# Expert feed-forward layer: split operands moved from float32r pairs to scaled fp16 pairs

A Trainium2 kernel in raw Bass, reviewed for correctness before it was run.

## The reference

~~~python
import numpy as np
import jax
import jax.numpy as jnp
def _softmax(x, axis=-1):
    return jax.nn.softmax(x, axis=axis)
def _gelu(x):
    return jax.nn.gelu(x, approximate=True)
def _silu(x):
    return jax.nn.silu(x)
def _sigmoid(x):
    return jax.nn.sigmoid(x)
def _layernorm(x, axis=-1, eps=1e-05):
    m = jnp.mean(x, axis=axis, keepdims=True)
    v = jnp.var(x, axis=axis, keepdims=True)
    return (x - m) / jnp.sqrt(v + eps)
def _scatter_add(tgt, idx, src, axis=0):
    return tgt.at[idx].add(src)
def _segment_sum(src, seg, n):
    return jax.ops.segment_sum(src, seg, n)
kernel_name = 'mk_gps_d1_gnn_r8_34b063'
def setup_inputs(seed: int=0):
    np.random.seed(seed)
    _w = jnp.asarray
    def _rec_inputs():
        import jax
        import jax.numpy as jnp
        _gk = jax.random.key(seed)
        x = -0.0002117 + 1 * jax.random.normal(jax.random.fold_in(_gk, 1), (6250, 256), jnp.float32)
        _s = jax.random.randint(jax.random.fold_in(_gk, 2), (100000,), 0, 6250, jnp.int32)
        _d = jax.random.randint(jax.random.fold_in(_gk, 3), (100000,), 0, 6250, jnp.int32)
        _loop = jnp.arange(6250, dtype=jnp.int32)
        src = jnp.concatenate([_s, _d, _loop])
        dst = jnp.concatenate([_d, _s, _loop])
        _o = jnp.argsort(dst, stable=True)
        src = src[_o]
        dst = dst[_o]
        return (x, src, dst)
    x, src, dst = _rec_inputs()
    def _L0_gnn_setup():
        import jax, jax.numpy as jnp
        import numpy as np
        N_NODES = 12500
        N_EDGES = 400000
        IN_FEAT = 256
        OUT_FEAT = 256
        EPS = 1e-12
        key = jax.random.key(seed)
        k1, k2, k3, k4, k5 = jax.random.split(key, 5)
        x = jax.random.normal(k1, (N_NODES, IN_FEAT), dtype=jnp.float32)
        W = jax.random.normal(k2, (IN_FEAT, OUT_FEAT), dtype=jnp.float32) / np.sqrt(IN_FEAT)
        b = jax.random.normal(k3, (OUT_FEAT,), dtype=jnp.float32) * 0.01
        src = jax.random.randint(k4, (N_EDGES,), 0, N_NODES, dtype=jnp.int32)
        dst = jax.random.randint(k5, (N_EDGES,), 0, N_NODES, dtype=jnp.int32)
        return {'x': x, 'W': W, 'b': b, 'src': src, 'dst': dst}
    _L0_gnn_all = _L0_gnn_setup()
    _L0_gnn_in = {k: v for k, v in _L0_gnn_all.items() if k in ('W', 'b')}
    del _L0_gnn_all
    def _L0_mix_setup():
        import jax, jax.numpy as jnp
        import numpy as np
        HEADS, DIM_HEAD = (8, 64)
        EPS = 1e-05
        def instance_norm(t):
            mu = jnp.mean(t, axis=-1, keepdims=True)
            var = jnp.mean((t - mu) ** 2, axis=-1, keepdims=True)
            return (t - mu) * jax.lax.rsqrt(var + EPS)
        key = jax.random.key(seed)
        k1, k2, k3, k4 = jax.random.split(key, 4)
        B, N, D = (8, 1024, 256)
        inner = HEADS * DIM_HEAD
        x = jax.random.normal(k1, (B, N, D), jnp.float32)
        w_qkv = jax.random.normal(k2, (3 * inner, D), jnp.float32) / np.sqrt(D).astype(np.float32)
        w_out = jax.random.normal(k3, (D, inner), jnp.float32) / np.sqrt(inner).astype(np.float32)
        b_out = 0.01 * jax.random.normal(k4, (D,), jnp.float32)
        return {'x': x, 'w_qkv': w_qkv, 'w_out': w_out, 'b_out': b_out}
    _L0_mix_all = _L0_mix_setup()
    _L0_mix_in = {k: v for k, v in _L0_mix_all.items() if k in ('w_qkv', 'w_out', 'b_out')}
    del _L0_mix_all
    def _L0_ffn_setup():
        import math
        import jax, jax.numpy as jnp
        import numpy as np
        CAPACITY_FACTOR = 1.25
        key = jax.random.key(seed)
        ks = jax.random.split(key, 5)
        B, L, D, F, E = (8, 1024, 256, 1024, 8)
        h = jax.random.normal(ks[0], (B, L, D), dtype=jnp.float32)
        gate_w = jax.random.normal(ks[1], (D, E), dtype=jnp.float32) * 0.02
        gate_b = jnp.zeros((E,), dtype=jnp.float32)
        w1 = jax.random.normal(ks[2], (E, D, F), dtype=jnp.float32) * (1.0 / math.sqrt(D))
        b1 = jnp.zeros((E, F), dtype=jnp.float32)
        w2 = jax.random.normal(ks[3], (E, F, D), dtype=jnp.float32) * (1.0 / math.sqrt(F))
        b2 = jnp.zeros((E, D), dtype=jnp.float32)
        return {'h': h, 'gate_w': gate_w, 'gate_b': gate_b, 'w1': w1, 'b1': b1, 'w2': w2, 'b2': b2}
    _L0_ffn_all = _L0_ffn_setup()
    _L0_ffn_in = {k: v for k, v in _L0_ffn_all.items() if k in ('gate_w', 'gate_b', 'w1', 'b1', 'w2', 'b2')}
    del _L0_ffn_all
    return {'x': x, 'src': src, 'dst': dst, 'L0_gnn_W': _L0_gnn_in['W'], 'L0_gnn_b': _L0_gnn_in['b'], 'L0_mix_w_qkv': _L0_mix_in['w_qkv'], 'L0_mix_w_out': _L0_mix_in['w_out'], 'L0_mix_b_out': _L0_mix_in['b_out'], 'L0_ffn_gate_w': _L0_ffn_in['gate_w'], 'L0_ffn_gate_b': _L0_ffn_in['gate_b'], 'L0_ffn_w1': _L0_ffn_in['w1'], 'L0_ffn_b1': _L0_ffn_in['b1'], 'L0_ffn_w2': _L0_ffn_in['w2'], 'L0_ffn_b2': _L0_ffn_in['b2']}
def reference(x, src, dst, L0_gnn_W, L0_gnn_b, L0_mix_w_qkv, L0_mix_w_out, L0_mix_b_out, L0_ffn_gate_w, L0_ffn_gate_b, L0_ffn_w1, L0_ffn_b1, L0_ffn_w2, L0_ffn_b2):
    import jax
    import jax.numpy as jnp
    def _L0_gnn_ref(x, W, b, src, dst):
        import jax, jax.numpy as jnp
        import numpy as np
        N_NODES = 12500
        N_EDGES = 400000
        IN_FEAT = 256
        OUT_FEAT = 256
        EPS = 1e-12
        N = x.shape[0]
        ones = jnp.ones(src.shape[0], dtype=x.dtype)
        deg_out = jnp.maximum(jax.ops.segment_sum(ones, src, num_segments=N), 1.0)
        deg_in = jnp.maximum(jax.ops.segment_sum(ones, dst, num_segments=N), 1.0)
        h = x * jax.lax.rsqrt(deg_out)[:, None]
        agg = jax.ops.segment_sum(h[src], dst, num_segments=N)
        h = agg * jax.lax.rsqrt(deg_in)[:, None]
        h = h @ W + b
        h = jax.nn.relu(h)
        nrm = jnp.maximum(jnp.linalg.norm(h, axis=1, keepdims=True), EPS)
        return h / nrm
    def _L0_mix_ref(x, w_qkv, w_out, b_out):
        import jax, jax.numpy as jnp
        import numpy as np
        HEADS, DIM_HEAD = (8, 64)
        EPS = 1e-05
        def instance_norm(t):
            mu = jnp.mean(t, axis=-1, keepdims=True)
            var = jnp.mean((t - mu) ** 2, axis=-1, keepdims=True)
            return (t - mu) * jax.lax.rsqrt(var + EPS)
        B, N, _ = x.shape
        H, Dh = (HEADS, DIM_HEAD)
        qkv = jnp.einsum('bnd,ed->bne', x, w_qkv)
        q, k, v = jnp.split(qkv, 3, axis=-1)
        def to_heads(t):
            return t.reshape(B, N, H, Dh).transpose(0, 2, 1, 3)
        q, k, v = (to_heads(q), to_heads(k), to_heads(v))
        k = instance_norm(k)
        v = instance_norm(v)
        dots = jnp.einsum('bhnd,bhne->bhde', k, v)
        out = jnp.einsum('bhnd,bhde->bhne', q, dots) / N
        out = out.transpose(0, 2, 1, 3).reshape(B, N, H * Dh)
        return jnp.einsum('bne,de->bnd', out, w_out) + b_out
    def _L0_ffn_ref(h, gate_w, gate_b, w1, b1, w2, b2):
        import math
        import jax, jax.numpy as jnp
        import numpy as np
        CAPACITY_FACTOR = 1.25
        B, L, D = h.shape
        E = gate_w.shape[1]
        T = B * L
        C = max(1, math.ceil(CAPACITY_FACTOR * T / E))
        x = h.reshape(T, D)
        logits = x @ gate_w + gate_b
        probs = jax.nn.softmax(logits, axis=-1)
        idx = jnp.argmax(probs, axis=-1)
        prb = jnp.take_along_axis(probs, idx[:, None], axis=1)[:, 0]
        one_hot = jax.nn.one_hot(idx, E, dtype=jnp.float32)
        pos = (jnp.cumsum(one_hot, axis=0) * one_hot).sum(-1).astype(jnp.int32) - 1
        kept = pos < C
        pos_safe = jnp.where(kept, pos, C)
        buf = jnp.zeros((E, C, D), dtype=h.dtype).at[idx, pos_safe].set(x, mode='drop')
        hmid = jax.nn.relu(jnp.einsum('ecd,edf->ecf', buf, w1) + b1[:, None, :])
        ybuf = jnp.einsum('ecf,efd->ecd', hmid, w2) + b2[:, None, :]
        pos_g = jnp.minimum(pos, C - 1)
        y_tok = ybuf[idx, pos_g] * (prb * kept)[:, None]
        y = y_tok.reshape(B, L, D)
        y = jnp.nan_to_num(y, nan=0.0, posinf=10000.0, neginf=-10000.0)
        return y
    xn = _layernorm(x, axis=-1)
    x = x + _L0_gnn_ref(xn, L0_gnn_W, L0_gnn_b, src, dst) + _L0_mix_ref(xn[None], L0_mix_w_qkv, L0_mix_w_out, L0_mix_b_out)[0]
    x = x + _L0_ffn_ref(_layernorm(x, axis=-1)[None], L0_ffn_gate_w, L0_ffn_gate_b, L0_ffn_w1, L0_ffn_b1, L0_ffn_w2, L0_ffn_b2)[0]
    return x
_drawn_inputs = setup_inputs
def setup_inputs(seed=0):
    import zlib
    import numpy as np
    out = dict(_drawn_inputs(seed))
    spreads = {'L0_ffn_gate_b': (0.0, 0.1), 'L0_ffn_b1': (0.0, 0.691), 'L0_ffn_b2': (0.0, 0.488)}
    factors = {'L0_gnn_b': 8.0, 'L0_mix_b_out': 4.807}
    for name, (base, spread) in spreads.items():
        noise = np.random.default_rng([zlib.crc32(name.encode()), seed]).standard_normal(out[name].shape)
        drawn = base * np.exp(spread * noise) if base else spread * noise
        out[name] = jnp.asarray(drawn.astype(out[name].dtype))
    for name, factor in factors.items():
        out[name] = (out[name] * factor).astype(out[name].dtype)
    return out
~~~

## The kernel before

This version passed the check below.

Parts that the change does not touch are left out, as marked.

~~~python
import concourse.bass as bass
import numpy as np
from concourse import mybir
from collections import namedtuple
from contextlib import ExitStack
F32 = mybir.dt.float32
F32R = mybir.dt.float32r
F16 = mybir.dt.float16
BF16 = mybir.dt.bfloat16
I32 = mybir.dt.int32
ALU = mybir.AluOpType
ACT = mybir.ActivationFunctionType
AX = mybir.AxisListType
P = 128
N = 6250
D = 256
DC = D // P
E = 206250
NB = -(-N // P)
NPAD = NB * P
LAST = N - (NB - 1) * P
EP = -(-E // P)
TAIL = E - (P - 1) * EP
HT = 32
NBE = NB + NB % 2
LOW = 64
HIGH = NPAD // LOW
HS = -(-EP // HT)
NT = HS * HT
HBUF = 2
HFIRST = 4
HLEAD = 1
ROW = 125
NROW = E // ROW
SC = 15
SP_ = NROW // SC
assert ROW * NROW == E and SC * SP_ == NROW and EP >= TAIL > 0
SLOT = 64
TILES = P // 2
CHUNK = 16
CG = CHUNK // 4
CHUNKS = TILES // CHUNK
GROUP = 4
SLOTS = TILES // GROUP
RING = 4
XMAX = E // SLOT + 1
H = 8
DH = 64
INNER = H * DH
IC = INNER // P
NE = 8
FF = 1024
FC = FF // P
CAP = -(-5 * N // (4 * NE))
CT = -(-CAP // P)
CROWS = CT * P
CLAST = CAP - (CT - 1) * P
CEVEN = -(-CAP // 2) * 2
HSCALE = 2048.0
TOKW = 2 * D
NQ = NB // 2
EPS = 1e-5
KV_C = 22
H_LATE = {KV_C: (21, 22, 23, *range(24, 35)), KV_C + 1: (*range(35, 40), *range(9)), NQ: (9, 10, 11, *range(40, NB))}
H_POOL = range(12, 21)
N_LATE = sum(len(t) for t in H_LATE.values())
H_TILES = 3
N_TILES = N_LATE - len(H_LATE[NQ]) + H_TILES
HPLACES = (0, 2)
assert HFIRST + HBUF + HBUF * KV_C + HLEAD == HS and KV_C + 2 == NQ
assert sorted((*H_POOL, *(t for ts in H_LATE.values() for t in ts))) == [*range(NB)]
assert all(t < 2 * q + 2 for q, ts in H_LATE.items() for t in ts)
G_PAIR, G_FIRST = 5, 3
EB = 7
ROW_PAIR = 3
assert 0 < NB % ROW_PAIR and 2 + NB // ROW_PAIR < KV_C
assert NB % EB == 0
KSTEP = 256.0
ROUTE_STEPS = 11
MIX_STEPS = 6
FIN_STEPS = ROUTE_STEPS + MIX_STEPS + 6
TINY = 1e-30
DG = D + NE
GROUPS = ((0, CT // 2), (CT // 2, CT // 4), (CT // 2 + CT // 4, CT - CT // 2 - CT // 4))
UPS = len(GROUPS) * FC
Y_STEPS = 2
NY = 4
NH = 4
XB = 6
ROWS_LATE = {1: 2, 2: 3}
def build(nc, x, src, dst, gnn_w, gnn_b, w_qkv, w_out, b_out, gate_w, gate_b, w1, b1, w2, b2, out):
    ctx = ExitStack()
    def sb(name, shape, dt=F32):
        return ctx.enter_context(nc.sbuf_tensor(name, shape, dt))
    def sem(name):
        return ctx.enter_context(nc.semaphore(name))
    def dram(name, shape, dt=F32):
        return nc.dram_tensor(name, shape, dt, kind="Internal").ap()
    src_pad = dram("src_pad", (E + SLOT,), I32)
    xnT_rows = dram("xnT_rows", ((NQ + 1) * P, 4 * D), F16)
    tok_rows = dram("tok_rows", (NPAD, TOKW))
    early = ExitStack()
    def room(stack, name, shape, dt=F32):
        return stack.enter_context(nc.sbuf_tensor(name, shape, dt, side="right"))
    reg_a = room(early, "reg_a", [P, NB * D])
    reg_c = room(early, "reg_c", [P, 8832])
    reg_e = room(early, "reg_e", [P, 4448])
    reg_w = room(early, "reg_w", [P, 4096])
    early.close()
    hid_hi, hid_lo = (room(ctx, f"hid_{n}", [P, FC, CROWS], F32R) for n in ("hi", "lo"))
    w1_hi, w1_lo = (room(ctx, f"w1_{n}", [P, DC, FF], F32R) for n in ("hi", "lo"))
    w2_hi, w2_lo = (room(ctx, f"w2_{n}", [P, FC, D], F32R) for n in ("hi", "lo"))
    xT_hi, xT_lo = (room(ctx, f"xT_{n}", [P, DC, CROWS], F32R) for n in ("hi", "lo"))
    y_fine, y_nan = (room(ctx, f"y_{n}", [P, D], I32) for n in ("fine", "nan"))
    reg_b = sb("reg_b", [P, NB * D])
    reg_d = sb("reg_d", [P, 3328])
    xn_all = reg_a[:, 0:NB * D].rearrange("p (t d) -> p t d", t=NB)
    ATN = NB * P // 2
    AT = [reg_a[:, k * ATN:(k + 1) * ATN].bitcast(F16).rearrange("p (h d) -> p h d", h=NB) for k in range(2)]
    HIN, LON = CHUNK * 2 * NB // 2, CHUNK * P // 2
    o = 2 * ATN
    hi_ring = [reg_a[:, o + k * HIN:o + (k + 1) * HIN].bitcast(F16).rearrange("p (t v) -> p t v", t=CHUNK)
               for k in range(RING + 1)]
    o += (RING + 1) * HIN
    assert o <= NB * D
    WN = DC * FF
    h_all = reg_b[:, :].bitcast(F16).rearrange("p (t d) -> p t d", t=NB)
    w1_raw = reg_b[:, 0:WN].rearrange("p (c f) -> p c f", c=DC)
    w2_raw = reg_b[:, WN:2 * WN].rearrange("p (f d) -> p f d", f=FC)
    GXN = CT * TOKW
    gx = [reg_b[:, 2 * WN + k * GXN:2 * WN + (k + 1) * GXN].rearrange("p (c d) -> p c d", c=CT) for k in range(2)]
    dst_rows = reg_b[:, 0:NB * ROW].rearrange("p (b j) -> p b j", b=NB)
    o = NB * ROW
    wkv_sq = reg_b[:, o:o + 1024].bitcast(BF16).rearrange("p (c e) -> p c e", c=DC)
# ... lines 135 to 276 left out
    bank = [ctx.enter_context(nc.psum_tensor(f"bank{k}", [P, 512], F32)) for k in range(8)]
# ... lines 278 to 328 left out
    WKV = {n: i + 1 for i, n in enumerate((
        "sq_set", "n2_ready", "norm_set", "norm_rt"))}
    unit_set, unit_hi, unit_lo = sem("unit_set"), sem("unit_hi"), sem("unit_lo")
    MIX = {n: i + 1 for i, n in enumerate((
# ... lines 333 to 395 left out
    XG = [(0, 4), (4, 20), (24, 24)]
# ... lines 397 to 448 left out
    def last_block(b):
        return fixed(b, NB - 1)
    def h_tiles(q, half):
        first = sum(len(t) for p, t in H_LATE.items() if p < q)
        cut = H_TILES if q == NQ else len(H_LATE[q]) // 2
# ... lines 454 to 486 left out
    def _(sp):
# ... lines 488 to 512 left out
        sp.dma_start(gate_b_bc[:, :], gate_b.rearrange("(a d) -> a d", a=1).to_broadcast([P, NE])).then_inc(b_in, 16)
        def pair_rows(rows, q):
            first, n = q * (2 * P), 2 * P
            if blocks_of(q) == 1:
# ... lines 517 to 555 left out
        def load_w1(e):
            sp.dma_start(w1_raw, w1[ds(e, 1), :, :].rearrange("e (c p) f -> p (e c) f", p=P)).then_inc(w1_in, 16)
        def load_w2(e):
            sp.dma_start(w2_raw, w2[ds(e, 1), :, :].rearrange("e (c p) f -> p (e c) f", p=P)).then_inc(w2_in, 16)
        def load_b2(e, k):
            sp.dma_start(b2_all[k][:, :], b2[ds(e, 1), :].to_broadcast([P, D])).then_inc(b2_in[k], 16)
        sp.wait_ge(agg_done, NB)
        load_w1(0)
# ... lines 564 to 567 left out
        def expert(e, k, more):
            if more:
                if fixed(e, 0):
                    sp.wait_ge(xT_ready, XG2)
                sp.wait_ge(w1_lo_set, e + 1)
                load_w1(e + 1)
                sp.wait_ge(w2_lo_set, e * 2 + 2)
                load_b2(e + 1, 1 - k)
                load_w2(e + 1)
# ... lines 577 to 582 left out
    def _(pool):
# ... lines 584 to 632 left out
        g.tensor_copy(utri16[:, :], utri[:, :]).then_inc(consts, 1)
        g.tensor_scalar(less16[:, :], ident[:, :], -1.0 / HSCALE, None, ALU.mult).then_inc(consts, 1)
        pool.wait_ge(row_set, 1)
        dst_table = dst.rearrange("(n r) -> n r", r=ROW)
# ... lines 637 to 682 left out
        def more(b, rounds):
            def work(r):
# ... lines 685 to 689 left out
                apart(pool)
                g.tensor_scalar(x_next[:, :], x_at[:, :], float(SLOT), float(E), ALU.add, ALU.min).then_inc(x_pool, 1)
                pool.wait_ge(x_pool, r * 3 + 2)
                apart(pool)
# ... lines 694 to 701 left out
        def block_keys(b, k):
# ... lines 703 to 707 left out
            apart(pool)
            g.tensor_scalar(key_off[:, :], iota_k[:, :], key_deg[:, :], 0.0, ALU.subtract, ALU.max).then_inc(key_mask, 1)
            pool.wait_ge(key_mask, b * 2 + 2)
            apart(pool)
            g.tensor_tensor(key_t[k][:, 0, :], key_t[k][:, 0, :], key_off, ALU.add).then_inc(key_set, 1)
        def h_part(tiles):
            for t in tiles:
                left = h_left[:, t % 2, :]
                chain(g.tensor_scalar(left, xn_all[:, t, :], deg_rs[:, t:t + 1], None, ALU.mult))
                chain(g.tensor_copy(h_all[:, t, 0:D], left))
                g.tensor_tensor(h_all[:, t, D:2 * D], left, h_all[:, t, 0:D], ALU.subtract).then_inc(h_pool, 1)
                if t > H_POOL[0]:
                    pool.wait_ge(h_pool, t - H_POOL[0])
# ... lines 721 to 737 left out
        def first(q):
            w = blocks_of(q)
            pool.wait_ge(x_ld, (NQ + 2) * 16 if fixed(q, NQ) else (q + 1) * 16)
            xt = fin_of(q).x[:, 0:w, :]
            g.tensor_tensor(xt, xt, b_out_bc[:, :].unsqueeze(1).to_broadcast([P, w, D]), ALU.add).then_inc(x_added, 1)
            if fixed(q, NQ):
                return
# ... lines 745 to 754 left out
                            ).then_inc(fin_scaled, 2)
        def tail():
            last_rounds = rounds_of(pool, NB - 1)
            first(NQ - 1)
            first(NQ)
            more(NB - 1, last_rounds)
        pool.wait_ge(b_in, 48)
        main_phase(pool, gnn, lambda b, s: None, lambda q, s: first(q), lambda q, s: None, tail)
        pool.wait_ge(agg_done, NB)
        pool.wait_ge(inv_set, 1)
        pool.wait_ge(tok_st, 16 * (NQ + 2))
        pool.wait_ge(out_st, 16 * (NQ + 2))
        def take_list(e, k):
            g.tensor_copy(take_idx[k][:, :], inv_i[:, ds(e * CT, CT)]).then_inc(take_set, 1)
            pool.wait_ge(take_set, e + 1)
            apart(pool)
        def take(k, c, sem_in):
            nc.gpsimd.indirect_dma_start(out=gx[k][:, c, :], out_offset=None, in_=tok_rows[:, :],
                                         in_offset=bass.IndirectOffsetOnAxis(ap=take_idx[k][:, c:c + 1], axis=0),
                                         bounds_check=N - 1, oob_is_err=False).then_inc(sem_in, 16)
        def low_w1(e):
            pool.wait_ge(w1_hi_set, e + 1)
            apart(pool)
            g.tensor_tensor(w1_lo[:, :, :], w1_raw, w1_hi[:, :, :].bitcast(F32), ALU.subtract).then_inc(w1_lo_set, 1)
        for e in range(2):
            take_list(e, e)
            for c in range(CT):
                take(e, c, gx_in[e][c * 2 // CT] if e else gx_first[c // 2])
        def expert(e, k, more):
            loop = not isinstance(e, int)
            if loop or e >= 2:
                for b_ in range(NY):
                    pool.wait_ge(y_st[b_], e * (16 * CT // NY) - 16 * CT // NY)
                apart(pool)
            g.tensor_copy(give_idx[k][:, :], inv_i[:, ds(e * CT, CT)]).then_inc(give_set, 1)
            after = loop or e < NE - 2
            if after:
                if fixed(e, 0):
                    for s_ in gx_first:
                        pool.wait_ge(s_, 32)
                else:
                    for s_ in gx_in[k]:
                        pool.wait_ge(s_, taken(e, k))
                    apart(pool)
                take_list(e + 2, k)
# ... lines 800 to 840 left out
    def _(act):
# ... lines 842 to 847 left out
        act.wait_ge(hi_set, 1)
        a.activation(hi16, hi_i.unsqueeze(2).to_broadcast([P, NT, 2]), ACT.Copy).then_inc(hi_set, 1)
        def weights_out(n):
            act.wait_ge(wT_ready, max(n + 1, 4))
# ... lines 852 to 867 left out
        def ln_vars(q):
# ... lines 869 to 875 left out
            act.wait_ge(ln_act, q * 2 + 2)
            a.activation(ln_sd[:, 0:w], ln_sq[:, 0:w], ACT.Sqrt, bias=eps[:, :], scale=1.0 / D).then_inc(ln_var, 1)
        def ln_rows(q):
            act.wait_ge(ln_bias, q + 1)
# ... lines 880 to 886 left out
        def high_T(q, k):
# ... lines 888 to 890 left out
            a.activation(turned[k][:, 0, 0:w, :], kvT_ps[:, 0:w * D].rearrange("p (m d) -> p m d", m=w), ACT.Copy,
                         scale=HSCALE).then_inc(kvT_out, 1)
        def low_T(q, k):
            w = blocks_of(q)
            act.wait_ge(kvT_ready, q * 2 + 2)
            a.activation(turned[k][:, 1, 0:w, :], kvT_ps[:, 0:w * D].rearrange("p (m d) -> p m d", m=w), ACT.Copy,
                         scale=HSCALE).then_inc(xnT_set, 1)
        def kv_squares(q, m):
            act.wait_ge(kv_ready, 2 if fixed(q, 0) and m == 0 else q * 4 + 2 * m + 1)
# ... lines 900 to 902 left out
            a.activation(sq[:, m, H:2 * H, 0:DH], kv_ps[m][1][:, :].rearrange("p (h d) -> p h d", d=DH), ACT.Square,
                         scale=HSCALE ** -2).then_inc(kv_sq, 1)
        def kv_copies(q, m):
            a.activation(k_sb[:, m, :], kv_ps[m][0][:, :], ACT.Copy, scale=HSCALE ** -2).then_inc(k_out, 1)
            act.wait_ge(hw_ready, q * 2 + m + 1)
            apart(act)
            a.activation(node_rows(q * 2 + m), hw_ps, ACT.Copy).then_inc(hw_out, 1)
        def kv_roots(q, m):
            act.wait_ge(kv_dve, q * 2 + m + 1)
            at = slice(m * 2 * H, (m + 1) * 2 * H)
            a.activation(kv_sd[:, at], kv_var[:, at], ACT.Sqrt, scale=1.0 / DH).then_inc(kv_root, 1)
        def after(q, n):
            return q + n if not isinstance(q, int) or q + n <= NQ else None
        def twice(ps):
            return ps.unsqueeze(3).to_broadcast([P, 2, TILES, 2])
        def key_evac(b, k):
            act.wait_ge(key_ready, b + 1)
            a.activation(kT[k], twice(key_ps), ACT.Copy).then_inc(key_out, 1)
        def row_sums(b, n):
            act.wait_ge(rows_ok, b + n)
            apart(act)
            for j in range(n):
                row = dst_rows[:, ds(b + j, 1), :].rearrange("p a r -> p (a r)")
                a.activation(row, row.bitcast(I32), ACT.Sign, bias=node_2[:, ds(b + j, 1)], scale=-2.0,
                             accum_out=row_less[:, ds(b + j, 1)]).then_inc(sums_set, 1)
        def kv_pair(q, k, rows=0):
            nxt, stat = after(q, 1), after(q, 2)
            kv_squares(q, 0)
# ... lines 931 to 952 left out
        def roots():
            act.wait_ge(deg_set, 1)
            a.activation(deg_sd[:, :], deg[:, :], ACT.Sqrt, scale=HSCALE ** 2).then_inc(deg_rt, 1)
            act.wait_ge(degin_set, 2)
            a.activation(in_sd[:, :], rin[:, :], ACT.Sqrt, scale=HSCALE ** 2).then_inc(deg_rt, 1)
        def h_high(q, half):
            for _, t in h_tiles(q, half):
                act.wait_ge(hw_out, t + 1)
                a.activation(h_all[:, t, 0:D], xn_all[:, t, :], ACT.Copy, scale=deg_rs[:, t:t + 1]).then_inc(h_hi, 1)
        def late_pair(q, k):
            kv_pair(q, k)
# ... lines 964 to 969 left out
        def early_steps():
# ... lines 971 to 993 left out
            act.wait_ge(unit_set, 3)
            a.activation(gw_hl[:, 0], gw_f, ACT.Copy, scale=HSCALE).then_inc(unit_hi, 1)
            ln_means(1)
            ln_vars(1)
# ... lines 998 to 1016 left out
        def agg_evac(b, k):
# ... lines 1018 to 1021 left out
            agg = last_fin.agg if fixed(b, NB - 1) else agg_s
            a.activation(agg[:, k, :], agg_ps[k][:, 0:D], ACT.Copy, scale=rin[:, ds(b, 1)]).then_inc(agg_out, 1)
        def more(b, k, rounds):
            def work(r):
                act.wait_ge(x_keyT, r + 1)
                apart(act)
                a.activation(x_kT, twice(key_ps), ACT.Copy).then_inc(x_keyT_out, 1)
                for s in range(SLOTS):
                    act.wait_ge(x_tile, r * SLOTS + s + 1)
# ... lines 1031 to 1050 left out
        def prepare(b, s):
# ... lines 1052 to 1057 left out
            if (b, s) == (1, 3):
                act.wait_ge(mix_prep, MIX["m_ready"])
                act.wait_ge(w_in2, 32)
                a.activation(mix_f[:, :, 0:D], m_ps[:, :].rearrange("p (c d) -> p c d", c=DC), ACT.Copy)
                a.activation(mix_f[:, :, D:DG], gate_w_sb[:, :, :], ACT.Copy).then_inc(mix_prep, 1)
            if (b, s) == (2, 1):
                act.wait_ge(mix_prep, MIX["mix_max"])
                a.activation(mix_bc[:, :], mix_bc[:, :], ACT.Sqrt).then_inc(mix_prep, 1)
            if (b, s) == (2, 8):
                act.wait_ge(mix_prep, MIX["mix_unit"])
                a.activation(mix_hl[:, 0], mix_f, ACT.Copy, scale=HSCALE).then_inc(mix_prep, 1)
        def first(q, s):
            w, o = blocks_of(q), fin_of(q)
# ... lines 1071 to 1078 left out
            if s == 11:
                act.wait_ge(fin_ss, q + 1)
                a.activation(o.nr[:, 0:w], o.ss[:, 0:w], ACT.Sqrt).then_inc(fin_nr, 1)
        def second(q, s):
            w, o = blocks_of(q), fin_of(q)
            if s == 3:
                act.wait_ge(fin_var, q + 1)
                a.activation(o.sd2[:, 0:w], o.mv[:, 0:w, 1], ACT.Sqrt, bias=eps[:, :]).then_inc(fin_sd2, 1)
            if s == 4:
                act.wait_ge(fin_xn2, q + 1)
                a.activation(o.xn2_hl[:, 0, 0:w, :], o.tok[:, 0:w, 0:D], ACT.Copy, scale=HSCALE).then_inc(fin_xn2_hi, 1)
            if s == 11:
                act.wait_ge(fin_xn2T, q + 1)
                a.activation(o.xn2T[:, :, 0:w, :], o.tp_ps[:, :, 0:w, :], ACT.Copy).then_inc(fin_xn2T_out, 1)
            if s == 15:
                exps(q)
        def exps(q, o=pair_route):
            act.wait_ge(route_d, q + 1)
            a.activation(o.exp, o.diff, ACT.Exp).then_inc(route_exp, 1)
        def high_w1(e):
            act.wait_ge(w1_in, (e + 1) * 16)
            a.activation(w1_hi[:, :, :], w1_raw, ACT.Copy).then_inc(w1_hi_set, 1)
        def tail():
            last_rounds = rounds_of(act, NB - 1)
            agg_evac(NB - 2, 1)
            for s in (8, 9, 11):
                first(NQ - 1, s)
            for s in (3, 4):
                second(NQ - 1, s)
            more(NB - 1, 0, last_rounds)
            agg_evac(NB - 1, 0)
            for s in (8, 9):
                first(NQ, s)
            second(NQ - 1, 11)
            first(NQ, 11)
            for s in (3, 4, 11):
                second(NQ, s)
            high_w1(0)
            exps(NQ - 1, last_route)
        main_phase(act, gnn, prepare, first, second, tail)
        def high_w2(e):
            act.wait_ge(w2_in, (e + 1) * 16)
            a.activation(w2_hi[:, :, :], w2_raw, ACT.Copy).then_inc(w2_hi_set, 1)
        def high_rows(e, ps):
            for p in ps:
                act.wait_ge(xT_ready, e * XG2 + p + 1)
                a.activation(xT_hi[:, :, p * 2 * P:(p + 1) * 2 * P],
                             bank[XB + p % 2][:, :].rearrange("p (c n) -> p c n", c=DC), ACT.Copy).then_inc(xT_hi_set, 1)
        act.sem_inc(hid_full_set, 4)
        act.wait_ge(inv_set, 1)
        act.wait_ge(tok_st, 16 * (NQ + 2))
        act.wait_ge(out_st, 16 * (NQ + 2))
        high_rows(0, (0,))
        high_w2(0)
        high_rows(0, (1,))
        def expert(e, k, more):
            count = filled(e, act)
            def hidden(g):
                at = columns(g)
                w = at.stop - at.start
                for f in range(FC):
                    n = e * UPS + g * FC + f
                    act.wait_ge(hid_lo_set, n + 1)
                    act.wait_ge(up_ready, n + 1)
                    apart(act)
                    a.activation(hid_full[f % NH][:, 0:w], bank[f % 4][:, 0:w], ACT.Relu,
                                 bias=b1_cols[:, ds(e * FC + f, 1)]).then_inc(hid_full_set, 1)
                    act.wait_ge(hid_full_set, n + 5)
                    a.activation(hid_hi[:, f, at], hid_full[f % NH][:, 0:w], ACT.Copy).then_inc(hid_hi_set, 1)
                    if fixed(e, 0) and g == 0 and f in ROWS_LATE:
                        high_rows(0, (ROWS_LATE[f],))
            def scale(g):
                for c in range(GROUPS[g][0], sum(GROUPS[g])):
                    t = e * CT + c
                    w = min(P, CAP - c * P)
                    act.wait_ge(y_read, t + 3)
                    apart(act)
                    a.activation(y_sb[c % 2][0:w, :], y_sum[c % 2][0:w, :], ACT.Copy, scale=slot_prb[0:w, ds(t, 1)]
                                 ).then_inc(y_scaled, 1)
                    if g == 0 and more:
                        high_rows(e + 1, rows_behind(c))
            for g in range(len(GROUPS)):
                if_filled(act, count, g, lambda: hidden(g),
                          ((hid_full_set, e * UPS + (g * FC + 4), FC), (hid_hi_set, e * UPS + g * FC, FC)))
            if more:
                high_w1(e + 1)
            for g, (t0, n) in enumerate(GROUPS):
                if_filled(act, count, g, lambda: scale(g), ((y_scaled, e * CT + t0, n),))
            if more:
                act.wait_ge(down_ready, (e + 1) * CT)
# ... lines 1169 to 1172 left out
    def _(pe):
        t_ = nc.tensor
        def transpose2(out_ps, rows):
            for c in range(DC):
                ins = t_.transpose(out_ps[:, c * P:(c + 1) * P], rows[:, c * P:(c + 1) * P], ident[:, :])
# ... lines 1178 to 1259 left out
        HALVES = ((0, 0), (0, 1), (1, 0))
# ... lines 1261 to 1315 left out
        def degrees():
# ... lines 1317 to 1322 left out
            t_.matmul(end_ps, next_col, edge_0[:, 1:NB + 1], start=False, stop=True).then_inc(end_ready, 1)
        def keys_T(lo, hi):
            for w, of in enumerate((lo, hi)):
                for half in range(2):
# ... lines 1327 to 1513 left out
        def rows_T(e, k, ps):
            for p in ps:
# ... lines 1516 to 1519 left out
                if p >= 2 or not fixed(e, 0):
                    pe.wait_ge(xT_lo_set, e * XG2 + p - 1)
                for i in range(2):
                    for c in range(DC):
# ... lines 1524 to 1526 left out
        def expert(e, k, more):
            pe.wait_ge(w1_lo_set, e + 1)
            pe.wait_ge(inv_set, 2)
            count = filled(e, pe)
            def up(g):
                at = columns(g)
                w = at.stop - at.start
                pe.wait_ge(xT_lo_set, e * XG2 + sum(GROUPS[g]) // 2)
                for f in range(FC):
                    fs = slice(f * P, (f + 1) * P)
                    pe.wait_ge(hid_full_set, e * UPS + g * FC + f + 1)
                    for c in range(DC):
                        t_.matmul(bank[f % 4][:, 0:w], w1_hi[:, c, fs], xT_hi[:, c, at], start=(c == 0), stop=False)
# ... lines 1540 to 1545 left out
            def down(g):
                if g:
                    pe.wait_ge(hid_lo_set, e * UPS + (g + 1) * FC + NH)
                for c in range(GROUPS[g][0], sum(GROUPS[g])):
                    w = min(P, CAP - c * P)
                    at = slice(c * P, c * P + w)
                    pe.wait_ge(y_read, e * CT + c + 1)
                    y_ps = bank[4 + c % 2][0:w, 0:D]
                    for f in range(FC):
                        if g + c == 0:
                            pe.wait_ge(hid_lo_set, e * UPS + f + 1 + NH)
                        t_.matmul(y_ps, hid_hi[:, f, at], w2_hi[:, f, :], start=(f == 0), stop=False)
                        t_.matmul(y_ps, hid_hi[:, f, at], w2_lo[:, f, :], start=False, stop=False)
# ... lines 1559 to 1562 left out
            for g in range(len(GROUPS)):
                if_filled(pe, count, g, lambda: up(g), ((up_ready, e * UPS + g * FC, FC),))
            pe.wait_ge(w2_lo_set, e * 2 + 2)
            for g, (t0, n) in enumerate(GROUPS):
                if_filled(pe, count, g, lambda: down(g), ((down_ready, e * CT + t0, n),))
# ... lines 1568 to 1572 left out
    def _(dve):
# ... lines 1574 to 1604 left out
        def hot(s, k):
            dve.wait_ge(hot_used, s + 1)
            marks(oh_lo[k], iota_v[:, 0:LOW], lo16[:, ds(s * HT, HT), :], ALU.is_equal)
            marks(oh_hi[k], iota_v[:, 0:HIGH], hi16[:, ds(s * HT, HT), :], ALU.is_equal).then_inc(hot_ready, 1)
        def early_steps():
            wkv_heads = wkv_f.rearrange("p c (h d) -> p c h d", d=DH)
            for s in range(HFIRST + HLEAD):
# ... lines 1612 to 1626 left out
                if s == 3:
# ... lines 1628 to 1634 left out
                    for h in range(2):
                        dve.wait_ge(unit_hi, h + 1)
                        v_.scalar_tensor_tensor(wkv_hl[:, 1, :, head_cols(h)], wkv_f[:, :, head_cols(h)], HSCALE,
                                                wkv_hl[:, 0, :, head_cols(h)], ALU.mult, ALU.subtract).then_inc(unit_lo, 1)
                    v_.tensor_scalar(kv_eps, kv_eps, EPS * DH, None, ALU.mult)
                    link(v_.reciprocal(gw_inv, norm_bc[:, :]))
# ... lines 1641 to 1654 left out
        def variances(q, m):
            at = slice(m * 2 * H, (m + 1) * 2 * H)
            dve.wait_ge(kv_sq, q * 2 + m + 1)
            v_.tensor_reduce(out=kv_var[:, at], in_=sq[:, m, :, :], op=ALU.add, axis=AX.X).then_inc(kv_dve, 1)
        def scaled_v(q, m):
            at = slice(m * 2 * H, (m + 1) * 2 * H)
# ... lines 1661 to 1698 left out
        def block_ends():
            dve.wait_ge(end_ready, 1)
            v_.tensor_tensor(deg_in[:, :], end_ps, edge_0[:, 0:NB], ALU.subtract).then_inc(degin_set, 1)
            dve.wait_ge(degin_set, 1)
            v_.tensor_scalar(rin[:, :], deg_in[:, :], 1.0, None, ALU.max).then_inc(degin_set, 1)
            v_.tensor_scalar(deg_k[:, :], deg_in[:, :], KSTEP, -KSTEP / 2, ALU.mult, ALU.add).then_inc(degin_set, 1)
        def key_halves(b):
            apart(dve)
# ... lines 1707 to 1709 left out
        def rounds():
# ... lines 1711 to 1713 left out
            link(v_.tensor_scalar(most_i[:, :], most_i[:, :], SLOT.bit_length() - 1, None, ALU.logical_shift_right))
            v_.tensor_scalar(more_r[:, :], most_i[:, :], -1.0, 0.0, ALU.add, ALU.max).then_inc(more_set, 1)
        def degrees(k):
            if k == 0:
# ... lines 1718 to 1742 left out
        def late_pair(q, _):
# ... lines 1744 to 1762 left out
            if q == NQ:
# ... lines 1764 to 1766 left out
                h_low(q, 1)
        def h_low(q, half):
            for n, t in h_tiles(q, half):
                dve.wait_ge(h_hi, n + 1)
                v_.scalar_tensor_tensor(h_all[:, t, D:2 * D], xn_all[:, t, :], deg_rs[:, t:t + 1], h_all[:, t, 0:D],
                                        ALU.mult, ALU.subtract).then_inc(h_lo, 1)
        def mix_input():
            dve.wait_ge(dots_done, NB + 2)
# ... lines 1775 to 1887 left out
        def last_scaled():
            dve.wait_ge(agg_out, NB + 2)
            gs = last_fin.g[:, 0, :]
            link(v_.tensor_tensor(gs, last_fin.agg[:, 0, :], norm_bc[:, :], ALU.mult))
            v_.tensor_tensor(gs, gs, gnn_b_bc[:, :], ALU.add).then_inc(fin_scaled, 2)
        def second(q, c):
            w, o = blocks_of(q), fin_of(q)
# ... lines 1895 to 1902 left out
            if c == 1:
                dve.wait_ge(fin_xn2_hi, q + 1)
                v_.scalar_tensor_tensor(o.xn2_hl[:, 1, 0:w, :], o.tok[:, 0:w, 0:D], HSCALE, o.xn2_hl[:, 0, 0:w, :],
                                        ALU.mult, ALU.subtract).then_inc(fin_xn2_lo, 1)
            if c == 3:
                dve.wait_ge(fin_gate, q + 1)
                choose(q, q)
                assert n[0] == FIN_STEPS, n
        def choose(p, q, w=2, o=pair_route):
# ... lines 1912 to 1916 left out
            step(v_.tensor_reduce(out=top, in_=logits, op=ALU.max, axis=AX.X), q)
            v_.tensor_tensor(diff, logits, top.unsqueeze(2).to_broadcast([P, w, NE]), ALU.subtract).then_inc(route_d, 1)
            dve.wait_ge(route_d, p + 1)
            step(v_.scalar_tensor_tensor(eq, diff, 0.0, wide(rev_8[:, :]), ALU.is_equal, ALU.mult), q)
# ... lines 1921 to 1926 left out
        def add_slots(p):
            dve.wait_ge(inv_added, p + 1)
            dve.wait_ge(slot_used, p + 2)
            v_.tensor_tensor(inv_acc[:, :], inv_acc[:, :], inv_ps, ALU.add).then_inc(inv_added, 1)
        def route(p, q, w=2, o=pair_route):
            pos, drop, base, place, slot = o.pos, o.drop, o.base, o.place, o.slot
# ... lines 1933 to 1972 left out
            choose(NQ - 1, NQ, 3, last_route)
            route(NQ - 1, NQ, 3, last_route)
            add_slots(NQ - 1)
        main_phase(dve, gnn, prepare, first, second, tail)
        dve.wait_ge(inv_added, NQ + 1)
        n_inv = [0]
        def chain(ins):
            n_inv[0] += 1
            ins.then_inc(inv_dve, 1)
            dve.wait_ge(inv_dve, n_inv[0])
        in_slot = inv_acc[:, 0:NE * CT]
        chain(v_.tensor_scalar(inv_m[:, :], in_slot, 0.0, float(2 * N), ALU.is_equal, ALU.mult))
        v_.scalar_tensor_tensor(inv_i[:, :], in_slot, -1.0, inv_m[:, :], ALU.add, ALU.add).then_inc(inv_set, 1)
        v_.tensor_copy(slot_prb[:, :], inv_acc[:, NE * CT:2 * NE * CT])
        v_.tensor_copy(tokens[:, :], total_ps[0:1, :]).then_inc(inv_set, 1)
        for k in range(NY):
            chain(v_.memset(y_out[k], 0.0))
        def low_rows(e, ps):
            for p in ps:
                at = slice(p * 2 * P, (p + 1) * 2 * P)
                dve.wait_ge(xT_hi_set, e * XG2 + p + 1)
                v_.tensor_tensor(xT_lo[:, :, at], bank[XB + p % 2][:, :].rearrange("p (c n) -> p c n", c=DC),
                                 xT_hi[:, :, at].bitcast(F32), ALU.subtract).then_inc(xT_lo_set, 1)
        dve.sem_inc(hid_lo_set, NH)
        dve.sem_inc(y_read, 2)
        low_rows(0, (0,))
        dve.wait_ge(w1_hi_set, 1)
        v_.tensor_tensor(w1_lo[:, :, :], w1_raw, w1_hi[:, :, :].bitcast(F32), ALU.subtract).then_inc(w1_lo_set, 1)
        low_rows(0, (1,))
        def expert(e, k, more):
            count = filled(e, dve)
            def low_hidden(g):
                at = columns(g)
                for f in range(FC):
                    dve.wait_ge(hid_hi_set, e * UPS + g * FC + f + 1)
                    v_.tensor_tensor(hid_lo[:, f, at], hid_full[f % NH][:, 0:at.stop - at.start],
                                     hid_hi[:, f, at].bitcast(F32), ALU.subtract).then_inc(hid_lo_set, 1)
                    if fixed(e, 0) and g == 0 and f in ROWS_LATE:
                        low_rows(0, (ROWS_LATE[f],))
                    if g == 0 and f in (1, 3):
                        half = slice((f // 2) * (FC // 2), (f // 2 + 1) * (FC // 2))
                        dve.wait_ge(w2_hi_set, e + 1)
                        v_.tensor_tensor(w2_lo[:, half, :], w2_raw[:, half, :], w2_hi[:, half, :].bitcast(F32),
                                         ALU.subtract).then_inc(w2_lo_set, 1)
            def fix(c):
                t = e * CT + c
                w = min(P, CAP - c * P)
                m = [0]
                def step(ins):
                    m[0] += 1
                    ins.then_inc(y_dve, 1)
                    dve.wait_ge(y_dve, t * Y_STEPS + m[0])
                if c or not isinstance(e, int) or e > 0:
                    dve.wait_ge(y_fixed, t)
                dve.wait_ge(y_scaled, t + 1)
                apart(dve)
                y, z = y_sb[c % 2][0:w, :], y_out[c % NY][0:w, :]
                fine, nan = y_fine[0:w, :], y_nan[0:w, :]
                v_.tensor_scalar(fine, y, 0.0, 0.0, ALU.mult, ALU.is_equal)
                v_.tensor_tensor(nan, y, y, ALU.not_equal)
                if c >= NY or not isinstance(e, int) or e > 0:
                    dve.wait_ge(y_st[c % NY], e * (16 * CT // NY) + c // NY * 16)
                    apart(dve)
                step(v_.tensor_scalar(z, y, 1e4, -1e4, ALU.min, ALU.max))
                apart(dve)
                step(v_.copy_predicated(z, fine, y))
                apart(dve)
                v_.copy_predicated(z, nan, zeros32[0:w, :]).then_inc(y_fixed, 1)
                if not more:
                    dve.wait_ge(y_fixed, t + 1)
                    v_.tensor_tensor(z, z, gx[k][0:w, c, D:2 * D], ALU.add).then_inc(y_ready, 1)
            def rows(g):
                t0, n = GROUPS[g]
                for c in range(t0, t0 + n + 1):
                    if c < t0 + n:
                        t = e * CT + c
                        w = min(P, CAP - c * P)
                        dve.wait_ge(down_ready, t + 1)
                        v_.tensor_tensor(y_sum[c % 2][0:w, :], bank[4 + c % 2][0:w, 0:D], b2_all[k][0:w, :], ALU.add
                                         ).then_inc(y_read, 1)
                    if c > t0:
                        fix(c - 1)
                    if g == 0 and more:
                        low_rows(e + 1, rows_behind(c))
            for g in range(len(GROUPS)):
                if_filled(dve, count, g, lambda: low_hidden(g), ((hid_lo_set, e * UPS + (g * FC + NH), FC),))
            dve.wait_ge(b2_in[k], (e // 2 + 1) * 16 if isinstance(e, int) else (e - k + 2) * 8)
            for g, (t0, n) in enumerate(GROUPS):
                if_filled(dve, count, g, lambda: rows(g), (
                    (y_read, e * CT + (t0 + 2), n), (y_dve, (e * CT + t0) * Y_STEPS, n * Y_STEPS),
                    (y_fixed, e * CT + t0, n)))
        each_expert(dve, expert)
_INS = ['x', 'src', 'dst', 'L0_gnn_W', 'L0_gnn_b', 'L0_mix_w_qkv', 'L0_mix_w_out', 'L0_mix_b_out',
        'L0_ffn_gate_w', 'L0_ffn_gate_b', 'L0_ffn_w1', 'L0_ffn_b1', 'L0_ffn_w2', 'L0_ffn_b2']
def kernel(**inputs):
    import numpy as _np
    import concourse.bacc as _bacc
    from concourse.bass_utils import run_bass_kernel_spmd as _run
    nc = _bacc.Bacc("TRN2", target_bir_lowering=False, num_devices=1)
    arrays, args = {}, []
    for name in _INS:
        a = _np.ascontiguousarray(inputs[name])
        arrays[f"in_{name}"] = a
        args.append(nc.dram_tensor(f"in_{name}", a.shape, mybir.dt.from_np(a.dtype), kind="ExternalInput").ap())
    args.append(nc.dram_tensor("out_0", (N, D), F32, kind="ExternalOutput").ap())
# ... lines 2078 to 2081 left out
~~~

## The change

The expert matmuls read their operands as fp16 high and low halves instead of float32r pairs, so that they run at 16-bit matmul speed while three products still give close to fp32 accuracy. Tokens and both weight matrices are scaled by `HSCALE` and hidden activations by `MSCALE`, which keeps the low halves in fp16's useful range. The scales are undone in the Relu's `scale` and in the evacuation that adds `b2`. The buffers keep their old footprint, and each row uses its first half.

~~~diff
--- before.py
+++ after.py
@@ -3,9 +3,8 @@
 from concourse import mybir
 from collections import namedtuple
 from contextlib import ExitStack
 F32 = mybir.dt.float32
-F32R = mybir.dt.float32r
 F16 = mybir.dt.float16
 BF16 = mybir.dt.bfloat16
 I32 = mybir.dt.int32
 ALU = mybir.AluOpType
@@ -56,8 +55,9 @@
 CROWS = CT * P
 CLAST = CAP - (CT - 1) * P
 CEVEN = -(-CAP // 2) * 2
 HSCALE = 2048.0
+MSCALE = 32.0
 TOKW = 2 * D
 NQ = NB // 2
 EPS = 1e-5
 KV_C = 22
@@ -106,12 +106,14 @@
     reg_c = room(early, "reg_c", [P, 8832])
     reg_e = room(early, "reg_e", [P, 4448])
     reg_w = room(early, "reg_w", [P, 4096])
     early.close()
-    hid_hi, hid_lo = (room(ctx, f"hid_{n}", [P, FC, CROWS], F32R) for n in ("hi", "lo"))
-    w1_hi, w1_lo = (room(ctx, f"w1_{n}", [P, DC, FF], F32R) for n in ("hi", "lo"))
-    w2_hi, w2_lo = (room(ctx, f"w2_{n}", [P, FC, D], F32R) for n in ("hi", "lo"))
-    xT_hi, xT_lo = (room(ctx, f"xT_{n}", [P, DC, CROWS], F32R) for n in ("hi", "lo"))
+    def half_room(name, rows, n):
+        return room(ctx, name, [P, rows, n])[:, :, :].bitcast(F16)[:, :, 0:n]
+    hid_hi, hid_lo = (half_room(f"hid_{n}", FC, CROWS) for n in ("hi", "lo"))
+    w1_hi, w1_lo = (half_room(f"w1_{n}", DC, FF) for n in ("hi", "lo"))
+    w2_hi, w2_lo = (half_room(f"w2_{n}", FC, D) for n in ("hi", "lo"))
+    xT_hi, xT_lo = (half_room(f"xT_{n}", DC, CROWS) for n in ("hi", "lo"))
     y_fine, y_nan = (room(ctx, f"y_{n}", [P, D], I32) for n in ("fine", "nan"))
     reg_b = sb("reg_b", [P, NB * D])
     reg_d = sb("reg_d", [P, 3328])
     xn_all = reg_a[:, 0:NB * D].rearrange("p (t d) -> p t d", t=NB)
@@ -772,11 +774,11 @@
             nc.gpsimd.indirect_dma_start(out=gx[k][:, c, :], out_offset=None, in_=tok_rows[:, :],
                                          in_offset=bass.IndirectOffsetOnAxis(ap=take_idx[k][:, c:c + 1], axis=0),
                                          bounds_check=N - 1, oob_is_err=False).then_inc(sem_in, 16)
         def low_w1(e):
-            pool.wait_ge(w1_hi_set, e + 1)
+            pool.wait_ge(w1_hi_set, e * 2 + 2)
             apart(pool)
-            g.tensor_tensor(w1_lo[:, :, :], w1_raw, w1_hi[:, :, :].bitcast(F32), ALU.subtract).then_inc(w1_lo_set, 1)
+            g.tensor_tensor(w1_lo[:, :, :], w1_raw, w1_hi[:, :, :], ALU.subtract).then_inc(w1_lo_set, 1)
         for e in range(2):
             take_list(e, e)
             for c in range(CT):
                 take(e, c, gx_in[e][c * 2 // CT] if e else gx_first[c // 2])
@@ -1096,8 +1098,10 @@
             act.wait_ge(route_d, q + 1)
             a.activation(o.exp, o.diff, ACT.Exp).then_inc(route_exp, 1)
         def high_w1(e):
             act.wait_ge(w1_in, (e + 1) * 16)
+            a.activation(w1_raw, w1_raw, ACT.Copy, scale=HSCALE).then_inc(w1_hi_set, 1)
+            act.wait_ge(w1_hi_set, e * 2 + 1)
             a.activation(w1_hi[:, :, :], w1_raw, ACT.Copy).then_inc(w1_hi_set, 1)
         def tail():
             last_rounds = rounds_of(act, NB - 1)
             agg_evac(NB - 2, 1)
@@ -1117,14 +1121,14 @@
             exps(NQ - 1, last_route)
         main_phase(act, gnn, prepare, first, second, tail)
         def high_w2(e):
             act.wait_ge(w2_in, (e + 1) * 16)
-            a.activation(w2_hi[:, :, :], w2_raw, ACT.Copy).then_inc(w2_hi_set, 1)
+            a.activation(w2_hi[:, :, :], w2_raw, ACT.Copy, scale=HSCALE).then_inc(w2_hi_set, 1)
         def high_rows(e, ps):
             for p in ps:
                 act.wait_ge(xT_ready, e * XG2 + p + 1)
                 a.activation(xT_hi[:, :, p * 2 * P:(p + 1) * 2 * P],
-                             bank[XB + p % 2][:, :].rearrange("p (c n) -> p c n", c=DC), ACT.Copy).then_inc(xT_hi_set, 1)
+                             bank[XB + p % 2][:, :].rearrange("p (c n) -> p c n", c=DC), ACT.Copy, scale=HSCALE).then_inc(xT_hi_set, 1)
         act.sem_inc(hid_full_set, 4)
         act.wait_ge(inv_set, 1)
         act.wait_ge(tok_st, 16 * (NQ + 2))
         act.wait_ge(out_st, 16 * (NQ + 2))
@@ -1141,11 +1145,11 @@
                     act.wait_ge(hid_lo_set, n + 1)
                     act.wait_ge(up_ready, n + 1)
                     apart(act)
                     a.activation(hid_full[f % NH][:, 0:w], bank[f % 4][:, 0:w], ACT.Relu,
-                                 bias=b1_cols[:, ds(e * FC + f, 1)]).then_inc(hid_full_set, 1)
+                                 bias=b1_cols[:, ds(e * FC + f, 1)], scale=HSCALE ** -2).then_inc(hid_full_set, 1)
                     act.wait_ge(hid_full_set, n + 5)
-                    a.activation(hid_hi[:, f, at], hid_full[f % NH][:, 0:w], ACT.Copy).then_inc(hid_hi_set, 1)
+                    a.activation(hid_hi[:, f, at], hid_full[f % NH][:, 0:w], ACT.Copy, scale=MSCALE).then_inc(hid_hi_set, 1)
                     if fixed(e, 0) and g == 0 and f in ROWS_LATE:
                         high_rows(0, (ROWS_LATE[f],))
             def scale(g):
                 for c in range(GROUPS[g][0], sum(GROUPS[g])):
@@ -1990,31 +1994,31 @@
         def low_rows(e, ps):
             for p in ps:
                 at = slice(p * 2 * P, (p + 1) * 2 * P)
                 dve.wait_ge(xT_hi_set, e * XG2 + p + 1)
-                v_.tensor_tensor(xT_lo[:, :, at], bank[XB + p % 2][:, :].rearrange("p (c n) -> p c n", c=DC),
-                                 xT_hi[:, :, at].bitcast(F32), ALU.subtract).then_inc(xT_lo_set, 1)
+                v_.scalar_tensor_tensor(xT_lo[:, :, at], bank[XB + p % 2][:, :].rearrange("p (c n) -> p c n", c=DC),
+                                        HSCALE, xT_hi[:, :, at], ALU.mult, ALU.subtract).then_inc(xT_lo_set, 1)
         dve.sem_inc(hid_lo_set, NH)
         dve.sem_inc(y_read, 2)
         low_rows(0, (0,))
-        dve.wait_ge(w1_hi_set, 1)
-        v_.tensor_tensor(w1_lo[:, :, :], w1_raw, w1_hi[:, :, :].bitcast(F32), ALU.subtract).then_inc(w1_lo_set, 1)
+        dve.wait_ge(w1_hi_set, 2)
+        v_.tensor_tensor(w1_lo[:, :, :], w1_raw, w1_hi[:, :, :], ALU.subtract).then_inc(w1_lo_set, 1)
         low_rows(0, (1,))
         def expert(e, k, more):
             count = filled(e, dve)
             def low_hidden(g):
                 at = columns(g)
                 for f in range(FC):
                     dve.wait_ge(hid_hi_set, e * UPS + g * FC + f + 1)
-                    v_.tensor_tensor(hid_lo[:, f, at], hid_full[f % NH][:, 0:at.stop - at.start],
-                                     hid_hi[:, f, at].bitcast(F32), ALU.subtract).then_inc(hid_lo_set, 1)
+                    v_.scalar_tensor_tensor(hid_lo[:, f, at], hid_full[f % NH][:, 0:at.stop - at.start], MSCALE,
+                                            hid_hi[:, f, at], ALU.mult, ALU.subtract).then_inc(hid_lo_set, 1)
                     if fixed(e, 0) and g == 0 and f in ROWS_LATE:
                         low_rows(0, (ROWS_LATE[f],))
                     if g == 0 and f in (1, 3):
                         half = slice((f // 2) * (FC // 2), (f // 2 + 1) * (FC // 2))
                         dve.wait_ge(w2_hi_set, e + 1)
-                        v_.tensor_tensor(w2_lo[:, half, :], w2_raw[:, half, :], w2_hi[:, half, :].bitcast(F32),
-                                         ALU.subtract).then_inc(w2_lo_set, 1)
+                        v_.scalar_tensor_tensor(w2_lo[:, half, :], w2_raw[:, half, :], HSCALE, w2_hi[:, half, :],
+                                                ALU.mult, ALU.subtract).then_inc(w2_lo_set, 1)
             def fix(c):
                 t = e * CT + c
                 w = min(P, CAP - c * P)
                 m = [0]
@@ -2047,10 +2051,10 @@
                     if c < t0 + n:
                         t = e * CT + c
                         w = min(P, CAP - c * P)
                         dve.wait_ge(down_ready, t + 1)
-                        v_.tensor_tensor(y_sum[c % 2][0:w, :], bank[4 + c % 2][0:w, 0:D], b2_all[k][0:w, :], ALU.add
-                                         ).then_inc(y_read, 1)
+                        v_.scalar_tensor_tensor(y_sum[c % 2][0:w, :], bank[4 + c % 2][0:w, 0:D], 1.0 / (HSCALE * MSCALE),
+                                                b2_all[k][0:w, :], ALU.mult, ALU.add).then_inc(y_read, 1)
                     if c > t0:
                         fix(c - 1)
                     if g == 0 and more:
                         low_rows(e + 1, rows_behind(c))
~~~

## The check

The check is the build for the chip, then a run in the instruction-level simulator with its race detector on. The run must end, and the outputs must be finite and agree with the reference within bounds. The ways it can end:

A. it passes
B. a data race: two accesses to the same memory (SBUF, PSUM or DRAM) that nothing orders, a PSUM bank conflict among them
C. a semaphore race: a wait that different increments can meet, or an increment or clear that is not ordered with a wait and can change what the wait sees
D. deadlock or hang: instructions wait on each other for ever, whether the build finds the cycle, the simulator stops, or the run times out
E. NaN or inf turns up in an output or on the way
F. wrong values: finite, but they differ from the reference by more than the check allows
G. a read of memory that was never written or still holds another tile's data, or an access out of bounds
H. the build refuses the kernel: no space, an operand or instruction that the hardware rules do not allow, or a check of the builder such as low-precision accumulation
I. the chip stops the program with an error

## The review, before the run

**Semaphores.** `high_w1` now increments `w1_hi_set` twice per expert. Its own wait is `e * 2 + 1`, Pool waits for `e * 2 + 2`, and DVE waits for 2 for expert 0. Only ACT increments it, in order, so the counts agree. PE waits on `w1_lo_set`, which still rises once per expert.

**In-place scaling of `w1_raw`.**
- ACT waits for `w1_in` before it rewrites the buffer.
- The second activation waits for the first.
- The low half reads the buffer after both.
- SP reloads only after `sp.wait_ge(w1_lo_set, e + 1)`.

No race found. No other shown line reads `w1_raw` unscaled.

**Layout.** `half_room` allocates the same fp32 bytes and takes the first `n` fp16 elements of each row of 2n. Addresses and aliases with the earlier regions are therefore subsets of the old ones. A bitcast of a 3-D pattern to a narrower type is not shown elsewhere, which leaves a small build risk.

**Operands.** GpSimd fp32 minus fp16 into fp16 already occurs in `h_part`. The `scalar_tensor_tensor` form with `HSCALE` already makes `wkv_hl`. Each new DVE instruction has at most one PSUM input. Matmuls take fp16 on both sides into fp32 PSUM.

**Scales.** Up carries 2048², undone by `scale=HSCALE ** -2` before the bias. Down carries 2048·32, undone by `1.0 / (HSCALE * MSCALE)` before `b2`. Both are right.

**Range for real tokens.**
- A normalised x of about 5 becomes about 10,000.
- w1 reaches about 640 and w2 about 320.
- Hidden values reach a few hundred.

All lie below 65,504, and the low halves keep enough bits.

**Range for empty slots.** This place deserves the least trust.
- An empty slot gets `inv_i = 0 - 1 + 2N = 12499`. The gather has `bounds_check=N - 1, oob_is_err=False`, so that row of `gx` is not written.
- CAP is 977 and CROWS is 1024, so rows 977 to 1023 are empty for every expert. Experts below capacity have more empty rows.
- `high_rows` and `low_rows` nevertheless convert whole 256-column blocks: `xT_hi[:, :, p*2*P:(p+1)*2*P]`.

The unwritten rows hold whatever was last in `reg_b`. `gx` lies at words 4096 to 12287, which are tiles 16 to 47 of `h_all`, written as fp16. No shown line clears them between `agg_done` and the gathers.

The high halves of `h_all` appear to be about 2048/sqrt(33), near 360, so their fp16 exponent field is about 23. Read as fp32, the upper half-word gives an exponent field of 184 to 191, a value of about 2^57 to 2^64.

With float32r this was harmless. The numbers were large but finite, stayed in their own slot, were multiplied by a zero `slot_prb` and were dropped by the scatter. Now `ACT.Copy, scale=HSCALE` turns 2^60 into 2^71 and writes fp16, which becomes inf. `low_rows` then computes 2^71 - inf = -inf. Where empty columns fall in a computed group, the up matmul adds infinities of both signs and gives NaN.

The NaN stays in its own column and then its own row. `copy_predicated(z, nan, zeros32...)` clears it and the scatter drops the row, so the final outputs should still be right. The version fails if the simulator objects to non-finite values on the way. It passes if only outputs are examined, if the fp16 cast saturates, or if a line left out clears `gx`.

**Unchanged parts.** The `if_filled` compensation counts cover semaphores whose totals did not change. `hid_full` and `y_sum` reuse keeps its waits. The y path is otherwise as before.

Chances: A 0.36, B 0.02, C 0.01, D 0.01, E 0.50, F 0.04, G 0.01, H 0.04, I 0.01.

Forecast: E

## The result

The version produced NaN or inf.

~~~text
NonfiniteError: xT_hi has 16658 nonfinite elements, 25.4180908203125%
~~~

## The repair

A later version passed the same check. Against the failing version:

~~~diff
--- before.py
+++ after.py
@@ -757,24 +757,27 @@
                             ).then_inc(fin_scaled, 2)
         def tail():
             last_rounds = rounds_of(pool, NB - 1)
             first(NQ - 1)
             first(NQ)
             more(NB - 1, last_rounds)
         pool.wait_ge(b_in, 48)
         main_phase(pool, gnn, lambda b, s: None, lambda q, s: first(q), lambda q, s: None, tail)
         pool.wait_ge(agg_done, NB)
+        for k in range(2):
+            g.memset(gx[k][:, :, 0:D], 0.0).then_inc(take_set, 1)
+        pool.wait_ge(take_set, 2)
         pool.wait_ge(inv_set, 1)
         pool.wait_ge(tok_st, 16 * (NQ + 2))
         pool.wait_ge(out_st, 16 * (NQ + 2))
         def take_list(e, k):
             g.tensor_copy(take_idx[k][:, :], inv_i[:, ds(e * CT, CT)]).then_inc(take_set, 1)
-            pool.wait_ge(take_set, e + 1)
+            pool.wait_ge(take_set, e + 3)
             apart(pool)
         def take(k, c, sem_in):
             nc.gpsimd.indirect_dma_start(out=gx[k][:, c, :], out_offset=None, in_=tok_rows[:, :],
                                          in_offset=bass.IndirectOffsetOnAxis(ap=take_idx[k][:, c:c + 1], axis=0),
                                          bounds_check=N - 1, oob_is_err=False).then_inc(sem_in, 16)
         def low_w1(e):
             pool.wait_ge(w1_hi_set, e * 2 + 2)
             apart(pool)
             g.tensor_tensor(w1_lo[:, :, :], w1_raw, w1_hi[:, :, :], ALU.subtract).then_inc(w1_lo_set, 1)
~~~

## Which parts matter

Each of these was run through the same check:

- only the part of the repair at lines 766 to 766 (from `pool.wait_ge(inv_set, 1)`) of the failing version: failed with a data race ("RaceCondition: Single-core race (core 0) / READ(take_idx0) without proper synchronization with prior op WRITE(take_idx0) which is Pool instruction #459, but this READ is only synchronized with Pool instructions through #458. / Prior Instruction I-1570 :  PL TensorCopy wait:S[out_st]>=416 out=[dt.int32@take_idx0_set:[[8, 128], [1, 8]]] in=[dt.int32@inv_i_set:[[64, 128], [1, 8]]]  update:S[take_set]++1")
- only the part of the repair at lines 771 to 771 (from `pool.wait_ge(take_set, e + 1)`) of the failing version: deadlocked ("DeadlockException: Deadlock detected! / simulate(): machine quiescent with 46 timeline(s) still parked — deadlock: /   core 0 I-15139: parked on DeviceAcquire { device: Engine { engine: PE, component: WAIT_STAGE }, role: OTHER, parts: DeviceParts { mask: 65535, mode: 0 } }")

## Why

**Cause.** The change narrows the expert operands to fp16 and multiplies them up first. `high_rows` now writes `xT_hi`, an fp16 view, with `ACT.Copy, scale=HSCALE`. Any input above about 65504 / 2048 ≈ 32 in magnitude overflows fp16, and the tool reported such results as nonfinite. A real normalised token stays well below that, but the rows that no token fills do not.

**How the bad values get there.**
- An empty slot has `in_slot` 0. `inv_m` is then 2N = 12500 and `inv_i` is 0 - 1 + 12500 = 12499.
- The gather has `bounds_check=N - 1, oob_is_err=False`, so it skips that row of `gx` and the old bytes stay.
- `CAP` is 977 and `CROWS` is 1024, so slots 977 to 1023 take no token, provided the omitted routing lines drop tokens past capacity as the reference does. An expert below capacity has more empty slots.
- `gx` lies in words 4096 to 12287 of `reg_b`. `h_all` is an fp16 view of the same buffer.
- Two fp16 values read as one fp32 word can be huge. An fp16 exponent field of 23, for instance, becomes an fp32 exponent field of 184 to 191, about 2^57 to 2^64.
- The rows are transposed into `bank[XB + p % 2]`, and `high_rows` converts whole 256-column blocks, empty columns included.

One such write covers 128 × 2 × 256 = 65536 elements, and 16658 / 65536 is exactly the reported 25.418 %. The message therefore counts the output of one `high_rows` instruction. With float32r the same stale numbers fitted, so the earlier version passed.

**The repair.** The two `g.memset(gx[k][:, :, 0:D], 0.0)` remove the fault. They stand after `pool.wait_ge(agg_done, NB)`, the same wait after which SP loads `w1` over `h_all`. Empty rows that no gather has filled now convert to 0. One clear suffices, because later gathers leave only zeros or earlier experts' finite token rows in a skipped row. This cures the values rather than silencing the check. Columns `D:2D` stay uncleared; they do not feed `xT_hi`.

The change from `e + 1` to `e + 3` does nothing for the values. The memsets raise `take_set` by 2, and every later wait must move by 2. The part runs show this:
- With the memset hunk alone, `take_set` is already 2 when `take_list(0, 0)` waits for 1. The wait no longer covers the `TensorCopy` into `take_idx0`, and the gather's read races with it.
- With `e + 3` alone, the copy in `take_list(0, 0)` raises `take_set` to 1 and Pool waits for 3. The next increment is in `take_list(1, 1)`, later in Pool's own order, so Pool waits for itself. The PE timeline in the message is one of 46 parked, not the origin.

**Not settled.** The message does not name the expert or the block `p`. The memset-only run stopped at the race, so only the full repair shows the values cured. That the stale words come from `h_all` rests on the shared region and the arithmetic; the lines that set `deg_rs` are left out, so the exponent 23 is an estimate.

## On a chip

Probably little harm to the result: in both matmuls an empty slot's infinities stay in its own column and row, `copy_predicated(z, nan, zeros32[0:w, :])` clears a NaN row, and its index 12499 is no node. This rests on the code alone; the scatter is left out, no shown page says what ScalarE writes when fp16 overflows, and nothing was run on a chip.

## The review in hindsight

The review forecast E and named the place where the run stopped. The deciding step was to ask what a gather with `oob_is_err=False` leaves in its skipped rows, place `gx` over `h_all`, and carry the stale word through the new conversion: "Now `ACT.Copy, scale=HSCALE` turns 2^60 into 2^71 and writes fp16, which becomes inf." The tool reported `xT_hi`, the output of that instruction.

It also saw why the same bytes were harmless with float32r, which is what made an old looseness a fault of this change.

One flaw is part of the hedge. One of the grounds for its 0.36 on a pass was that only outputs might be examined, and these "should still be right", although option E covers values on the way. Its other grounds, a saturating cast and a clear in the omitted lines, could not be ruled out from the printed code. The estimate "near 360" depends on `deg_rs`, whose lines are left out; the review did mark it with "appear to be".

## What to carry to other kernels

When operands are narrowed to fp16, check the range of every element the conversion reads, padding and empty slots included, not only that of real data. A gather that skips out-of-range rows leaves the buffer's earlier contents there, and these may be another dtype's bits; clear the buffer before its first use, ordered after the last access to the old contents and before the gather, and check that what later gathers leave in skipped rows is in range too. If the clearing instruction increments a semaphore already in use, shift every later wait on it by the same amount: here the clear alone gave a data race, and the shifted wait alone a deadlock.
